# A change to a kernel

A Trainium2 kernel in Tile. Each change is traced through the code before it is run; then its result is given, and at the end why.

## The inputs

From the reference program:

~~~python
kernel_name = 'mk_recurrent_d1_jaxref_r4_cca3bb'
_drawn_inputs = setup_inputs
def setup_inputs(seed: int=0):
    np.random.seed(seed)
    _w = jnp.asarray
    def _L0_attn_setup():
        import jax, jax.numpy as jnp
        import numpy as np
        BATCH, SEQ, D_MODEL, N_HEADS, D_HEAD = (2, 512, 512, 16, 128)
        ATTN_SCALE = np.sqrt(D_HEAD).astype(np.float32)
        IGNORE = jnp.float32(-100000.0)
        key = jax.random.key(seed)
        ks = jax.random.split(key, 5)
        init = 1.0 / np.sqrt(D_MODEL)
        return {'x': jax.random.normal(ks[0], (BATCH, SEQ, D_MODEL), jnp.float32), 'W_Q': jax.random.normal(ks[1], (N_HEADS, D_MODEL, D_HEAD), jnp.float32) * init, 'W_K': jax.random.normal(ks[2], (N_HEADS, D_MODEL, D_HEAD), jnp.float32) * init, 'W_V': jax.random.normal(ks[3], (N_HEADS, D_MODEL, D_HEAD), jnp.float32) * init, 'W_O': jax.random.normal(ks[4], (N_HEADS, D_HEAD, D_MODEL), jnp.float32) * init, 'b_Q': jnp.zeros((N_HEADS, D_HEAD), jnp.float32), 'b_K': jnp.zeros((N_HEADS, D_HEAD), jnp.float32), 'b_V': jnp.zeros((N_HEADS, D_HEAD), jnp.float32), 'b_O': jnp.zeros((D_MODEL,), jnp.float32)}
    _L0_attn_in = _L0_attn_setup()
    def _L0_ffn_setup():
        import jax, jax.numpy as jnp
        import numpy as np
        HIDDEN = 512
        INTER = 1408
        B, S = (2, 512)
        def _ternary(key, shape):
            return jax.random.randint(key, shape, -1, 2).astype(jnp.float32)
        key = jax.random.key(seed)
        ks = jax.random.split(key, 7)
        x = jax.random.normal(ks[0], (B, S, HIDDEN), dtype=jnp.float32)
        gate_w = _ternary(ks[1], (INTER, HIDDEN))
        up_w = _ternary(ks[2], (INTER, HIDDEN))
        down_w = _ternary(ks[3], (HIDDEN, INTER))
        gate_s = jax.random.uniform(ks[4], (INTER,), minval=0.01, maxval=0.1, dtype=jnp.float32)
        up_s = jax.random.uniform(ks[5], (INTER,), minval=0.01, maxval=0.1, dtype=jnp.float32)
        down_s = jax.random.uniform(ks[6], (HIDDEN,), minval=0.01, maxval=0.1, dtype=jnp.float32)
        return {'x': x, 'gate_w': gate_w, 'up_w': up_w, 'down_w': down_w, 'gate_s': gate_s, 'up_s': up_s, 'down_s': down_s}
    _L0_ffn_in = _L0_ffn_setup()
    _d = {'L0_attn_x': _L0_attn_in['x'], 'L0_attn_W_Q': _L0_attn_in['W_Q'], 'L0_attn_W_K': _L0_attn_in['W_K'], 'L0_attn_W_V': _L0_attn_in['W_V'], 'L0_attn_W_O': _L0_attn_in['W_O'], 'L0_attn_b_Q': _L0_attn_in['b_Q'], 'L0_attn_b_K': _L0_attn_in['b_K'], 'L0_attn_b_V': _L0_attn_in['b_V'], 'L0_attn_b_O': _L0_attn_in['b_O'], 'L0_ffn_gate_w': _L0_ffn_in['gate_w'], 'L0_ffn_up_w': _L0_ffn_in['up_w'], 'L0_ffn_down_w': _L0_ffn_in['down_w'], 'L0_ffn_gate_s': _L0_ffn_in['gate_s'], 'L0_ffn_up_s': _L0_ffn_in['up_s'], 'L0_ffn_down_s': _L0_ffn_in['down_s']}
    _x0 = _d['L0_attn_x']
    _d['L0_attn_x'] = jax.random.normal(jax.random.fold_in(jax.random.key(seed), 1), (4, 512, 512), dtype=_x0.dtype)
    del _x0
    return _d
def setup_inputs(seed=0):
    import zlib
    import numpy as np
    out = dict(_drawn_inputs(seed))
    spreads = {'L0_attn_b_Q': (0.0, 0.315),
     'L0_attn_b_K': (0.0, 0.8),
     'L0_attn_b_V': (0.0, 0.1),
     'L0_attn_b_O': (0.0, 0.1)}
    factors = {}
    for name, (base, spread) in spreads.items():
        noise = np.random.default_rng([zlib.crc32(name.encode()), seed]).standard_normal(out[name].shape)
        drawn = base * np.exp(spread * noise) if base else spread * noise
        out[name] = jnp.asarray(drawn.astype(out[name].dtype))
    for name, factor in factors.items():
        out[name] = (out[name] * factor).astype(out[name].dtype)
    return out
~~~

## The kernel

This version passes the check below. Parts that the changes do not touch are left out, as marked.

~~~python
import math
from contextlib import ExitStack
import concourse.bass as bass
import concourse.tile as tile
from concourse import mybir
from concourse.bass import ts
from concourse.masks import make_causal_mask, make_identity
from concourse._compat import with_exitstack
F32 = mybir.dt.float32
F32R = mybir.dt.float32r
I32 = mybir.dt.int32
AF = mybir.ActivationFunctionType
ALU = mybir.AluOpType
AX = mybir.AxisListType
PSUM = bass.MemoryType.PSUM
P = 128
HG = 2
IGNORE = -100000.0
EPS = 1e-5
BIG = 3.0e38
WARM = 20
LINGER = 8
LOW_BITS = (1 << 12) - 1
class Split:
    def __init__(self, hi, lo):
        self.hi, self.lo = hi, lo
    def __getitem__(self, at):
        return Split(self.hi[at], self.lo[at])
    @property
    def hi32(self):
        return self.hi.bitcast(F32)
# ... lines 32 to 47 left out
):
    nc = tc.nc
    B, S, D = x.shape
    H, E = w_o.shape[0], w_o.shape[1]
    NF = gate_w.shape[0]
    ND = D // P
    NT = S // P
    NG = H // HG
    SCALE = 1.0 / math.sqrt(E)
    const = ctx.enter_context(tc.tile_pool(name="const", bufs=1))
    keep = ctx.enter_context(tc.tile_pool(name="keep", bufs=1))
    dram = ctx.enter_context(tc.tile_pool(name="dram", bufs=1, space=bass.MemoryType.DRAM))
    xnT = [
        Split(
            keep.tile([P, ND, S], F32R, name=f"xh{b}", tag=f"xh{b}"),
            keep.tile([P, ND, S], F32R, name=f"xl{b}", tag=f"xl{b}"),
# ... lines 64 to 66 left out
    acc_d = [
        [dram.tile([P, D], F32, name=f"acc{b}_{t}", tag=f"acc{b}_{t}") for t in range(NT)]
        for b in range(B)
    ]
    sum_d = [dram.tile([P, 2 * D], F32, name=f"sum{f}", tag=f"sum{f}") for f in range(NF)]
    def mm3(ps, a, b, first, last):
        nc.tensor.matmul(ps, a.hi, b.lo, start=first, stop=False)
        nc.tensor.matmul(ps, a.hi, b.hi, start=False, stop=False)
        nc.tensor.matmul(ps, a.lo, b.hi, start=False, stop=last)
    def mm3_all(ps, pairs):
        todo = [
            (getattr(a, i), getattr(b, k))
            for i, k in (("hi", "hi"), ("lo", "hi"), ("hi", "lo"))
            for a, b in pairs
        ]
        for n, (l, r) in enumerate(todo):
            nc.tensor.matmul(ps, l, r, start=n == 0, stop=n == len(todo) - 1)
            if side:
                side.pop(0)()
    side = []
    with ExitStack() as at:
        here = at.enter_context(tc.tile_pool(name="here", bufs=1))
        lnp = at.enter_context(tc.tile_pool(name="lnp", bufs=NT))
        small = at.enter_context(tc.tile_pool(name="small", bufs=8))
        rawp = at.enter_context(tc.tile_pool(name="rawp", bufs=4))
        wqkp = at.enter_context(tc.tile_pool(name="wqkp", bufs=2))
        wvop = at.enter_context(tc.tile_pool(name="wvop", bufs=1))
        qkp = at.enter_context(tc.tile_pool(name="qkp", bufs=1))
        vp = at.enter_context(tc.tile_pool(name="vp", bufs=2 * NT))
        pp = at.enter_context(tc.tile_pool(name="pp", bufs=1))
        zp = at.enter_context(tc.tile_pool(name="zp", bufs=HG + 1))
        ap = at.enter_context(tc.tile_pool(name="ap", bufs=4))
        ps_st = at.enter_context(tc.tile_pool(name="ps_st", bufs=3, space=PSUM))
        ps_mm = at.enter_context(tc.tile_pool(name="ps_mm", bufs=5, space=PSUM))
        x_in = {}
        def load_x(b, t):
            xt = lnp.tile([P, D], F32, name="xt", tag="xt")
            nc.sync.dma_start(out=xt, in_=x[b, ts(t, P), :])
            x_in[b, t] = xt
        here.tile([P, 40], F32, name="pad")
        ident = here.tile([P, P], F32, name="ident")
        mask = here.tile([P, S], F32, name="mask")
        eps = here.tile([P, 1], F32, name="eps")
        def load_const(pool, src, shape, name):
            t = pool.tile(shape, F32, name=name)
            nc.gpsimd.dma_start(out=t, in_=src)
            return t
        load_on = [nc.sync]
        def stage(src, name):
            r = rawp.tile([P, D], F32, name=name, tag="raw")
            load_on[0].dma_start(out=r, in_=src)
            return r
        def split_w(dst, raw):
            nc.scalar.copy(dst.hi, raw)
            return lambda on: on.tensor_tensor(dst.lo, raw, dst.hi32, ALU.subtract)
        def flat(s):
            return Split(s.hi.rearrange("p c e -> p (c e)"), s.lo.rearrange("p c e -> p (c e)"))
        def weight(pool, shape, name, tag):
            return Split(
                pool.tile(shape, F32R, name=name + "h", tag=tag + "h"),
                pool.tile(shape, F32R, name=name + "l", tag=tag + "l"),
            )
        wq, wk, wv, wo = {}, {}, {}, {}
        pending = []
        def split_pending(n, on=nc.gpsimd):
            lows = []
            for due, dst, raw in [p for p in pending if p[0] <= n]:
                lows.append(split_w(dst, raw))
                if on is not None:
                    lows[-1](on)
            pending[:] = [p for p in pending if p[0] > n]
            return lows
        def prepare(due, dst, src, name):
            pending.append((due, dst, stage(src, name)))
        def prepare_qk(h, due, due_k=None):
            for d, src, n, when in ((wq, w_q, "wq", due), (wk, w_k, "wk", due_k or due)):
                d[h] = weight(wqkp, [P, ND, E], f"{n}{h}", n)
                prepare(when, flat(d[h]), src[h].rearrange("p c e -> p (c e)"), f"{n}r{h}")
        def prepare_v(g, due):
            both = wvop.tile([P, 2, ND, HG * E], F32R, name=f"wv{g}", tag="wv")
            wv[g] = Split(both[:, 0], both[:, 1])
            wv[g].both = both
            half = ND // 2
            for i in range(2):
                c = slice(i * half, (i + 1) * half)
                src = w_v[g][:, c, :].rearrange("p c e -> p (c e)")
                prepare(due, flat(wv[g][:, c, :]), src, f"wvr{g}_{i}")
        def prepare_o(g, due):
            wo[g] = weight(wvop, [P, HG, D], f"wo{g}", "wo")
            for i in range(HG):
                prepare(due, wo[g][:, i, :], w_o[g * HG + i], f"wor{g}_{i}")
        xn_of, lo_of = {}, {}
        mv_of, ln_of = {}, {}
        def ln_stats(b, tt, only=None, mv=None):
            todo = list(enumerate(tt))
            if only is not None:
                todo = todo[only]
            if mv is None:
                mv = small.tile([P, len(tt), 2], F32, name="mv")
            for k, t in todo:
                st = small.tile([P, 6], F32, name="st")
                nc.vector.bn_stats(out=st, in_=x_in[b, t])
                nc.vector.bn_aggr(out=mv[:, k, :], in_=st)
            mv_of[b, tuple(tt)] = mv
            return mv
        def ln_sd(b, tt):
            mv = mv_of.pop((b, tuple(tt)))
            sd = small.tile([P, len(tt)], F32, name="sd")
            nc.scalar.activation(sd, mv[:, :, 1], AF.Sqrt, bias=eps)
            for k, t in enumerate(tt):
                ln_of[b, t] = mv[:, k, :], sd[:, k : k + 1]
        def table(func):
            nc.scalar.activation(small.tile([P, 1], F32, name="junk"), eps, func)
        def warm_up(n=WARM):
            junk = ps_st.tile([P, NT, P], F32, name="warm", tag="st")
            for k in range(n):
                nc.tensor.transpose(junk[:, k % NT, :], ident, ident)
        def ln_normalize(b, t):
            xt = x_in.pop((b, t))
            mv, sd = ln_of.pop((b, t))
            rstd = small.tile([P, 1], F32, name="rstd")
            nc.vector.reciprocal(rstd, sd)
            xn = lnp.tile([P, D], F32, name="xn")
            nc.vector.tensor_scalar(xn, xt, mv[:, 0:1], rstd, ALU.subtract, ALU.mult)
            xn_of[b, t] = xn
        def ln_transpose(b, t):
            for step in ln_transposes(b, t):
                step()
        def ln_transposes(b, t):
# ... lines 196 to 199 left out
            def step(c):
                if c == 0:
                    tr.append(pool.tile([P, ND, P], F32, name="tr", tag=tag))
                nc.tensor.transpose(tr[0][:, c, :], xn[:, ts(c, P)], ident)
                if c == ND - 1:
                    nc.scalar.copy(to.hi, tr[0])
                    lo_of[b, t] = lambda: nc.vector.tensor_tensor(
                        to.lo, tr[0], to.hi32, ALU.subtract
                    )
            return [lambda c=c: step(c) for c in range(ND)]
        def ln_low(b, t):
            lo_of.pop((b, t))()
        v_of, v_rest = {}, []
        def project_v(g, b, t):
            v = weight(vp, [P, HG * E], f"v{g}_{b}_{t}", "v")
            if g == 0:
                ps = ps_mm.tile([P, HG * E], F32, name="psv", tag="mm")
# ... lines 217 to 219 left out
            else:
                ps = ps_mm.tile([P, 2, HG * E], F32, name="psv", tag="mm")
# ... lines 222 to 230 left out
                if not v_rest:
                    v_rest.append(lnp.tile([P, D], F32, name="v_rest", tag="xn"))
# ... lines 233 to 237 left out
        def project(b, h, w, bias, name, parts=1):
            both = qkp.tile([P, 2, S], F32R, name=name, tag=name)
            q = Split(both[:, 0, :], both[:, 1, :])
            q.both = both
            for k in range(parts):
                at_ = ts(k, S // parts)
                ps = ps_mm.tile([P, S // parts], F32, name="ps" + name, tag="mm")
# ... lines 245 to 251 left out
        PACK = ((3,), (2,), (1, 0))
        Q = 32
        NQ = P // Q
        NS = NT * (NT + 1) // 2
        row = [t * (t + 1) // 2 * P for t in range(NT)]
        slot = [j * NT - j * (j - 1) // 2 for j in range(NT)]
        def softmax(qT, kT, between):
            p = pp.tile([P, NS * P], F32, name="p", tag="p")
            of = [p[:, row[t] : row[t] + (t + 1) * P] for t in range(NT)]
            nmax = {}
            for pack in PACK:
                sc = ps_st.tile([P, S], F32, name="sc", tag="st")
# ... lines 264 to 275 left out
                for t in pack:
                    n = (t + 1) * P
                    add = mask[:, S - n :]
                    if t == 0:
                        add = small.tile([P, P], F32, name="add", bufs=1)
                        nc.vector.tensor_tensor(add, two[:, P:], mask[:, S - P :], ALU.add)
                    nmax[t] = small.tile([P, 1], F32, name="nmax", bufs=8)
# ... lines 283 to 292 left out
            for pack in PACK:
                for t in pack:
                    tot = small.tile([P, 1], F32, name="tot", bufs=8)
                    rtot = small.tile([P, 1], F32, name="rtot", bufs=8)
# ... lines 297 to 304 left out
        def turn_p(of):
            sq = pp.tile([P, NQ, NS, Q], F32, name="sq", tag="sq")
# ... lines 307 to 318 left out
            by_query = dram.tile([NQ, Q, NQ, NS * Q], F32, name="turn", tag="turn", bufs=2)
# ... lines 320 to 323 left out
            raw = pp.tile([P, NQ, NS * Q], F32, name="ptr", tag="ptr", bufs=2)
# ... lines 325 to 329 left out
        def p_split():
            both = pp.tile([P, 2, NS, P], F32R, name="pt", tag="pt")
            pt = Split(both[:, 0], both[:, 1])
            pt.both = both
            return pt
# ... lines 335 to 339 left out
                def dst(part):
                    return part[:, :, k * Q : (k + half) * Q].rearrange(
                        "p s (b i) -> p b s i", i=Q
                    )
# ... lines 344 to 347 left out
        def transpose_p(of):
            pt = p_split()
            pairs = [(j, t) for j in range(NT) for t in range(j, NT)]
            for s0 in range(0, NS, NT):
                n = min(NT, NS - s0)
                tr = ps_st.tile([P, n, P], F32, name="trp", tag="st")
# ... lines 354 to 360 left out
        def attend(h, pt, vs, joined):
            z = ps_mm.tile([P, NT, P], F32, name="z", tag="mm")
# ... lines 363 to 373 left out
            if joined:
                z2 = ps_mm.tile([P, 2, P], F32, name="z2", tag="mm")
# ... lines 376 to 381 left out
            def leave(at_, src):
                nc.scalar.activation(zT.hi[:, at_], src, AF.Identity, bias=bias)
                nc.vector.scalar_tensor_tensor(
                    zT.lo[:, at_], src, bias, zT.hi32[:, at_], ALU.add, ALU.subtract
                )
# ... lines 387 to 390 left out
            rest = small.tile([P, 2, P], F32, name="rest", bufs=1)
# ... lines 392 to 397 left out
        def load_acc(g, b, t, a=None):
            if g > 0:
                if a is None:
                    a = ap.tile([P, D], F32, name="a", tag="a")
                nc.scalar.dma_start(out=a, in_=acc_d[b][t])
                acc_in[b, t] = a
        def project_out(g, b, t, zTs):
            ps = ps_mm.tile([P, D], F32, name="pso", tag="mm")
            for i in range(HG):
                mm3(ps, zTs[i][:, t, :], wo[g][:, i, :], i == 0, i == HG - 1)
            if g == 0:
                a = ap.tile([P, D], F32, name="a", tag="a")
                nc.vector.tensor_tensor(a, ps, bo_bc, ALU.add)
            else:
                a = acc_in.pop((b, t))
                nc.vector.tensor_tensor(a, ps, a, ALU.add)
            nc.sync.dma_start(out=acc_d[b][t], in_=a)
        def small_const():
            t = const.tile([P, 3 * H + 2 * NF], F32, name="consts")
            nc.scalar.dma_start(out=t, in_=consts)
            parts, at_ = [], 0
            for n in (H, H, H, NF, NF):
                parts.append(t[:, at_ : at_ + n])
                at_ += n
            return parts
        bits = here.tile([P, D], I32, name="bits")
        found = []
        def load_look(src, name):
            raw = lnp.tile([P, D], F32, name=name, tag="xt")
            nc.scalar.dma_start(out=raw, in_=src)
            return raw
        def look(*tiles):
            for t in tiles:
                nc.vector.tensor_tensor(bits, bits, t.bitcast(I32), ALU.bitwise_or)
        def chores():
            sums = [lnp.tile([P, D], F32, name=f"sums{k}", tag="xn") for k in range(2)]
# ... lines 434 to 461 left out
        def low_bits():
            nc.vector.tensor_single_scalar(bits, bits, LOW_BITS, ALU.bitwise_and)
            low = here.tile([P, 1], F32, name="low")
            nc.vector.tensor_reduce(low, bits, AX.X, ALU.max)
            return low
        def any_of(low):
            tot = ps_mm.tile([1, 1], F32, name="lows", tag="mm")
            nc.tensor.matmul(tot, low, ones, start=True, stop=True)
            got = const.tile([1, 1], I32, name="inexact")
            nc.vector.tensor_copy(got, tot)
            return got
        with tc.manual_schedule():
# ... lines 474 to 485 left out
            ones = here.tile([P, 1], F32, name="ones")
# ... lines 487 to 536 left out
            def attend_last(before, pt):
                g, b, i = before
                joined = B * HG < heads.index(before) < len(heads) - 3
                zs.setdefault((g, b), []).append(attend(g * HG + i, pt, v_of[g, b], joined))
            for n, (g, b, i) in enumerate(heads):
# ... lines 542 to 551 left out
                def fill(ks):
                    for t in ks:
                        if i == 0 and not (n == 0 and t < 2):
                            project_v(g, b, t)
                        if i == HG - 1 and prev is not None:
                            project_out(*prev, t, zs[prev])
                early = n < HG * HG or nxt is None
                norms = [lambda t=t: ln_normalize(b + 1, t) for t in range(NT)] if ln_next else []
                of = softmax(qT, kT, norms if n > 0 else [])
                if n > 0 and early:
# ... lines 562 to 596 left out
                if nxt is None:
                    a_last = wvop.tile([P, NT, D], F32, name="a_last", tag="wv")
# ... lines 599 to 619 left out
                if ln_next:
                    side.extend([lambda: None] * (2 * ND))
                    for t in range(NT):
                        side.extend(ln_transposes(b + 1, t))
                        side.append(lambda t=t: ln_low(b + 1, t))
                    fill(range(half, NT))
                    while side:
# ... lines 627 to 632 left out
                if not ln_next:
                    fill(range(half, NT))
                before = g, b, i
                if n == len(heads) - 4:
                    assert found
                    low = low_bits()
                if n == len(heads) - 3:
                    inexact = any_of(low)
            last = (NG - 1, B - 1)
            zs[last].append(attend(H - 1, pt, v_of[last], False))
            for t in range(NT):
                project_out(*last, t, zs[last])
            warm_up(LINGER)
    def silu_product(o, pd, c, a, xt):
        nc.vector.tensor_tensor(o[:, c], pd, ds_bc[:, c], ALU.mult)
        nc.scalar.activation(o[:, c], o[:, c], AF.Silu)
        nc.vector.tensor_tensor(o[:, c], o[:, c], a[:, c], ALU.mult)
        nc.vector.tensor_tensor(o[:, c], o[:, c], xt[:, c], ALU.add)
    def ffn_exact():
        with ExitStack() as ff:
            tp = ff.enter_context(tc.tile_pool(name="tp", bufs=1))
            fw = ff.enter_context(tc.tile_pool(name="fw", bufs=3))
            wdp = ff.enter_context(tc.tile_pool(name="wdp", bufs=1))
            hp = ff.enter_context(tc.tile_pool(name="hp", bufs=NF + 1))
            fp = ff.enter_context(tc.tile_pool(name="fp", bufs=2))
            fa = ff.enter_context(tc.tile_pool(name="fa", bufs=3))
            ps_x = ff.enter_context(tc.tile_pool(name="ps_x", bufs=3, space=PSUM))
            ps_y = ff.enter_context(tc.tile_pool(name="ps_y", bufs=1, space=PSUM))
            ps_z = ff.enter_context(tc.tile_pool(name="ps_z", bufs=2, space=PSUM))
            ps_d = ff.enter_context(tc.tile_pool(name="ps_d", bufs=2, space=PSUM))
            N2, D2 = S // 2, ND // 2
            PLAIN = (4, 1, 0, 0)
            blk = [
                [[xnT[b][:, k * D2 : (k + 1) * D2, ts(n, N2)] for n in range(2)] for k in range(2)]
                for b in range(B)
            ]
            first_t = Split(
                tp.tile([P, 3, D2, N2], F32R, name="th"), tp.tile([P, 3, D2, N2], F32R, name="tl")
            )
            t_of = {}
            def sums_of(b):
                (b11, b12), (b21, b22) = blk[b]
                if b < 2:
                    home = first_t
                else:
                    home = Split(
                        *(
                            part.rearrange("p c s -> p (c s)")[:, : 3 * D2 * N2].rearrange(
                                "p (k c s) -> p k c s", k=3, c=D2
                            )
                            for part in (xnT[b - 2].hi, xnT[b - 2].lo)
                        )
                    )
                t1, t2, t4 = (home[:, k] for k in range(3))
                t_of[b] = t1, t2, b12, t4
                p, q = (fp.tile([P, D2, N2], F32, name=n, tag=n, bufs=1) for n in ("tp", "tq"))
                dve = nc.vector.tensor_tensor
                def low(part):
                    return part.lo.bitcast(F32)
                steps = (
                    (p, b12.hi32, b11.hi32, ALU.subtract),
                    (q, low(b12), low(b11), ALU.subtract),
                    (p, p, q, ALU.add),
                    (t1, p),
                    (q, b22.hi32, p, ALU.subtract),
                    (q, q, low(b22), ALU.add),
                    (t1.lo, p, t1.hi32, ALU.subtract),
                    (t2, q),
                    (p, b21.hi32, q, ALU.subtract),
                    (p, p, low(b21), ALU.add),
                    (t2.lo, q, t2.hi32, ALU.subtract),
                    (t4, p),
                    (q, q, b11.hi32, ALU.subtract),
                    (q, q, low(b11), ALU.subtract),
                    (t4.lo, p, t4.hi32, ALU.subtract),
                    (b12, q),
                    (b12.lo, q, b12.hi32, ALU.subtract),
                )
                for o, *of in steps:
                    if len(of) == 1:
                        nc.scalar.copy(o.hi, *of)
                    else:
                        dve(o, *of)
                        yield
            wd, hid = {}, {}
            def load_down(k):
                wd[k] = wdp.tile([P, D], F32R, name=f"wd{k}", tag=f"wd{k}")
                nc.gpsimd.dma_start(out=wd[k], in_=down_w[k])
            def load(src, shape, tag, bufs=None):
                t = fw.tile(shape, F32R, name=tag, tag=tag, **({"bufs": bufs} if bufs else {}))
                nc.gpsimd.dma_start(out=t, in_=src)
                return t
            def product(ps, w, x_, more=False):
                todo = [
                    (w[:, c, :], part[:, c, :])
                    for part in (x_.hi, x_.lo)
                    for c in range(w.shape[1])
                ]
                for k, (l, r) in enumerate(todo):
                    nc.tensor.matmul(
                        ps, l, r, start=not more and k == 0, stop=k == len(todo) - 1,
                        skip_group_check=more,
                    )
            def leave_hid(b, hd):
                s = Split(
                    hp.tile([P, S], F32R, name="hh", tag="hh"),
                    hp.tile([P, S], F32R, name="hl", tag="hl"),
                )
                hid.setdefault(b, []).append(s)
                nc.scalar.copy(s.hi, hd)
                yield
                nc.vector.tensor_tensor(s.lo, hd, s.hi32, ALU.subtract)
            def times(o, up, f, sg):
                nc.vector.scalar_tensor_tensor(
                    o, up, us_sb[:, f : f + 1], sg, ALU.mult, ALU.mult
                )
            def silu(g, f):
                nc.scalar.activation(g, g, AF.Silu, scale=gs_sb[:, f : f + 1])
            def plain(b, f):
                g = load(gate_w[f], [P, ND, P], "wg")
                u1 = load(up_w[f][:, :D2], [P, D2, P], "wu1", 2)
                u2 = load(up_w[f][:, D2:], [P, D2, P], "wu2", 4)
                pg = ps_x.tile([P, S], F32, name="pg", tag="x")
                pu = ps_z.tile([P, S], F32, name="pu", tag="z")
                x_ = xnT[b]
                gated = []
                def gate():
                    product(pg, g, x_)
                    for k in range(2):
                        sg = fp.tile([P, N2], F32, name=f"sg{k}", tag=f"sg{k}")
                        nc.scalar.activation(
                            sg, pg[:, ts(k, N2)], AF.Silu, scale=gs_sb[:, f : f + 1]
                        )
                        gated.append(sg)
                def up():
                    product(pu, u1, x_[:, :D2, :])
                    product(pu, u2, x_[:, D2:, :], True)
                    hd = fp.tile([P, S], F32, name="hd")
                    for k in range(2):
                        times(hd[:, ts(k, N2)], pu[:, ts(k, N2)], f, gated[k])
                    for _ in leave_hid(b, hd):
                        pass
                return [(1, gate), (5, up)]
            def seven(b, f):
                (b11, _), (b21, b22) = blk[b]
                t1, t2, t3, t4 = t_of[b]
                g = load(gate_w[f], [P, ND, P], "wg")
                u2_ = load(up_w[f][:, D2:], [P, D2, P], "wu2", 4)
                s_ = load(sum_d[f][:, : 3 * D2 * P].rearrange("p (c i) -> p c i", i=P),
                          [P, 3 * D2, P], "ws")
                s4 = load(sum_d[f][:, 3 * D2 * P :].rearrange("p (c i) -> p c i", i=P),
                          [P, D2, P], "ws4", 4)
                s1, s2, s3 = (s_[:, k * D2 : (k + 1) * D2] for k in range(3))
                px = ps_x.tile([P, N2], F32, name="px", tag="x")
                pz = ps_z.tile([P, N2], F32, name="pz", tag="z")
                made = {}
                def temp(name):
                    made[name] = fp.tile(
                        [P, N2], F32, name=name, tag=name, bufs=1 if name in ("s1", "u3") else 2
                    )
                    return made[name]
                def plus(o, ps, t):
                    nc.vector.tensor_tensor(temp(o), ps, made[t], ALU.add)
                def at0():
                    product(px, g[:, :D2], b11)
                    nc.scalar.copy(temp("s1"), px)
                def at1():
                    py = ps_y.tile([P, N2], F32, name="py", tag="y")
                    product(py, g[:, D2:], b21)
                    plus("sg0", py, "s1")
                def at3():
                    product(px, s2, t2, True)
                    nc.scalar.copy(temp("u2"), px)
                    silu(made["sg0"], f)
                def at5():
                    product(pz, s1, t1)
                def at6():
                    product(px, s3, t3, True)
                    nc.scalar.copy(temp("u3"), px)
                def at8():
                    plus("c22", pz, "u3")
                def at9():
                    product(px, u2_, t4, True)
                    made["hd"] = fp.tile([P, S], F32, name="hd")
                def at10():
                    times(made["hd"][:, :N2], px, f, made["sg0"])
                def at11():
                    product(pz, s4, b22, True)
                    plus("sg1", pz, "u2")
                def at13():
                    silu(made["sg1"], f)
                def at14():
                    times(made["hd"][:, N2:], made["c22"], f, made["sg1"])
                    made["left"] = leave_hid(b, made["hd"])
                def at16():
                    next(made["left"])
                def at17():
                    next(made["left"], None)
                return [
                    (0, at0), (1, at1), (3, at3), (5, at5), (6, at6), (8, at8), (9, at9),
                    (10, at10), (11, at11), (13, at13), (14, at14), (16, at16), (17, at17),
                ]
            tail_in = {}
            def load_tail(b, t):
                a = fa.tile([P, D], F32, name="fa")
                nc.sync.dma_start(out=a, in_=acc_d[b][t])
                xt = fa.tile([P, D], F32, name="fx")
                nc.sync.dma_start(out=xt, in_=x[b, ts(t, P), :])
                tail_in[b, t] = a, xt
            class Down:
                def __init__(self, b, t, c=slice(0, D), store=nc.sync, o=None):
                    self.b, self.t, self.c, self.store = b, t, c, store
                    self.o = fp.tile([P, D], F32, name="o") if o is None else o
                    self.ps = ps_d.tile([P, c.stop - c.start], F32, name="pd", tag="pd")
                def add(self, ff_):
                    for f in ff_:
                        h_ = hid[self.b][f][:, ts(self.t, P)]
                        for part in (h_.hi, h_.lo):
                            nc.tensor.matmul(
                                self.ps, part, wd[f][:, self.c],
                                start=f == 0 and part is h_.hi,
                                stop=f == NF - 1 and part is h_.lo,
                            )
                    return self
                def leave(self, last=True):
                    a, xt = tail_in[self.b, self.t]
                    silu_product(self.o, self.ps, self.c, a, xt)
                    self.store.dma_start(
                        out=out[self.b, ts(self.t, P), self.c], in_=self.o[:, self.c]
                    )
            with tc.manual_schedule():
                events, sums = [], sums_of(0)
                def run(upto):
                    events.sort(key=lambda e: e[0])
                    while events and events[0][0] < upto:
                        events.pop(0)[1]()
                def advance(n=99):
                    for _ in range(n):
                        next(sums, None)
                units = [(b, f) for b in range(B) for f in range(NF)]
                for k, (b, f) in enumerate(units):
                    at_ = 7 * k
                    if b > 0 and f == 1:
                        run(at_)
                        for e in [e for e in events if e[2] == k - 2]:
                            events.remove(e)
                            e[1]()
                        if b == 1:
                            sums = sums_of(b)
                            advance()
                        for t in range(NT):
                            Down(b - 1, t).add(range(NF)).leave()
                            if t + 3 < NT:
                                load_tail(b - 1, t + 3)
                    if f < PLAIN[b]:
                        unit = plain(b, f)
                        if b == 0:
                            advance((6, 3, 2, 1)[f])
                    else:
                        if b == 0 and f == PLAIN[b]:
                            advance()
                        unit = seven(b, f)
                    if b == 0:
                        load_down(f)
                    if 0 < b < B - 1 and f == 2:
                        sums = sums_of(b + 1)
                    if 0 < b < B - 1 and 2 <= f < 9:
                        unit = sorted(
                            unit + [(2, lambda: advance(1)), (5, lambda: advance(1))],
                            key=lambda e: e[0],
                        )
                    events += [(at_ + n, what, k) for n, what in unit]
                    run(at_ + 7)
                    if f == NF - 1:
                        for t in range(3):
                            load_tail(b, t)
                last = B - 1
                n0 = 7 * len(units)
                d0 = Down(last, 0).add(range(0, 4))
                run(n0 + 3)
                d0.add(range(4, 7))
                run(n0 + 5)
                d0.add(range(7, NF - 1))
                run(n0 + 99)
                d1 = Down(last, 1).add(range(NF - 1))
                d0.add([NF - 1]).leave()
                load_tail(last, 3)
                d1.add([NF - 1]).leave()
                Down(last, 2).add(range(NF)).leave()
                h_ = D // 2
                d3 = Down(last, 3, slice(0, h_)).add(range(NF))
                d3.leave()
                Down(last, 3, slice(h_, D), nc.scalar, d3.o).add(range(NF)).leave()
    def ffn(exact):
        with ExitStack() as ff:
            fraw = None if exact else ff.enter_context(tc.tile_pool(name="fraw", bufs=2))
            fw = ff.enter_context(tc.tile_pool(name="fw", bufs=6 if exact else 2))
            wdp = ff.enter_context(tc.tile_pool(name="wdp", bufs=1))
            hp = ff.enter_context(tc.tile_pool(name="hp", bufs=NF + 1))
            fp = ff.enter_context(tc.tile_pool(name="fp", bufs=2))
            fa = ff.enter_context(tc.tile_pool(name="fa", bufs=NT if exact else 2))
            ps_g = ff.enter_context(tc.tile_pool(name="ps_g", bufs=2, space=PSUM))
            ps_d = ff.enter_context(tc.tile_pool(name="ps_d", bufs=2, space=PSUM))
            def fsplit(pool, shape, name, tag):
                return Split(
                    pool.tile(shape, F32R, name=name + "h", tag=tag + "h"),
                    pool.tile(shape, F32R, name=name + "l", tag=tag + "l"),
                )
            def fweight(pool, src, name, tag):
                hi = pool.tile([P, D], F32R, name=name + "h", tag=tag + "h")
                if exact:
                    nc.gpsimd.dma_start(out=hi, in_=src)
                    return Split(hi, None)
                lo = pool.tile([P, D], F32R, name=name + "l", tag=tag + "l")
                raw = fraw.tile([P, D], F32, name="r" + name, tag="fraw")
                nc.sync.dma_start(out=raw, in_=src)
                nc.scalar.copy(hi, raw)
                nc.vector.tensor_tensor(lo, raw, hi.bitcast(F32), ALU.subtract)
                return Split(hi, lo)
            def mm(ps, acts, w, weights_stay, first, last):
                pairs = [(acts.lo, w.hi), (acts.hi, w.hi)]
                if not exact:
                    pairs.append((acts.hi, w.lo))
                for k, (a, b) in enumerate(pairs):
                    l, r = (b, a) if weights_stay else (a, b)
                    nc.tensor.matmul(
                        ps, l, r, start=first and k == 0, stop=last and k == len(pairs) - 1
                    )
            wd, hid = {}, {}
            def gate_up(b, f):
                ps = {}
                ws = {}
                for n, src in (("g", gate_w), ("u", up_w)):
                    ws[n] = fweight(fw, src[f].rearrange("p c i -> p (c i)"), f"w{n}{f}", "w" + n)
                if b == 0 and f >= NF // 2:
                    for k in range(2 * (f - NF // 2), min(NF, 2 * (f - NF // 2 + 1))):
                        wd[k] = fweight(wdp, down_w[k], f"wd{k}", f"wd{k}")
                for n in "gu":
                    ps[n] = ps_g.tile([P, S], F32, name="p" + n, tag="p" + n)
                    w = Split(ws[n].hi.rearrange("p (c i) -> p c i", i=P),
                              None if exact else ws[n].lo.rearrange("p (c i) -> p c i", i=P))
                    for c in range(ND):
                        mm(ps[n], xnT[b][:, c, :],
                           Split(w.hi[:, c, :], None if exact else w.lo[:, c, :]),
                           True, c == 0, c == ND - 1)
                sg = fp.tile([P, S], F32, name="sg")
                nc.scalar.activation(sg, ps["g"], AF.Silu, scale=gs_sb[:, f : f + 1])
                hd = fp.tile([P, S], F32, name="hd")
                nc.vector.scalar_tensor_tensor(
                    hd, ps["u"], us_sb[:, f : f + 1], sg, ALU.mult, ALU.mult
                )
                s = fsplit(hp, [P, S], f"h{f}", "h")
                nc.scalar.copy(s.hi, hd)
                nc.vector.tensor_tensor(s.lo, hd, s.hi32, ALU.subtract)
                hid.setdefault(b, []).append(s)
            tail_in = {}
            def load_tail(b, tt):
                for t in tt:
                    a = fa.tile([P, D], F32, name="fa")
                    nc.sync.dma_start(out=a, in_=acc_d[b][t])
                    xt = fa.tile([P, D], F32, name="fx")
                    nc.sync.dma_start(out=xt, in_=x[b, ts(t, P), :])
                    tail_in[b, t] = a, xt
            def down(b, t, parts=1, store=nc.sync):
                if not exact:
                    load_tail(b, [t])
                a, xt = tail_in.pop((b, t))
                o = fp.tile([P, D], F32, name="o")
                for k in range(parts):
                    c = ts(k, D // parts)
                    pd = ps_d.tile([P, D // parts], F32, name="pd")
                    for f in range(NF):
                        w = Split(wd[f].hi[:, c], None if exact else wd[f].lo[:, c])
                        mm(pd, hid[b][f][:, ts(t, P)], w, False, f == 0, f == NF - 1)
                    nc.vector.tensor_tensor(o[:, c], pd, ds_bc[:, c], ALU.mult)
                    nc.scalar.activation(o[:, c], o[:, c], AF.Silu)
                    nc.vector.tensor_tensor(o[:, c], o[:, c], a[:, c], ALU.mult)
                    nc.vector.tensor_tensor(o[:, c], o[:, c], xt[:, c], ALU.add)
                    (store if k == parts - 1 else nc.sync).dma_start(out=out[b, ts(t, P), c], in_=o[:, c])
            with tc.manual_schedule():
                for b in range(B):
                    for f in range(NF):
                        gate_up(b, f)
                        if f == 0 and b > 0:
                            for t in range(NT):
                                down(b - 1, t)
                    if exact:
                        load_tail(b, range(NT))
                for t in range(NT):
                    down(B - 1, t, *((2, nc.scalar) if t == NT - 1 else ()))
    flag = nc.values_load(inexact, min_val=0, max_val=P * LOW_BITS)
    with tc.If(flag == 0) as cond:
        ffn_exact()
    with cond.Else():
        ffn(False)
def kernel(**inputs):
    import numpy as np
    import concourse.bacc as bacc
    from concourse.bass_utils import run_bass_kernel_spmd
    a = {k: np.asarray(v) for k, v in inputs.items()}
    x = a["L0_attn_x"]
    H, D, E = a["L0_attn_W_Q"].shape
    F = a["L0_ffn_gate_w"].shape[0]
    ND, NF = D // P, F // P
    def by_head(w):
        return w.reshape(H, ND, P, E).transpose(0, 2, 1, 3)
    def by_chunk(w):
        return w.reshape(NF, P, ND, P).transpose(0, 3, 2, 1)
    laid = {
        "x": x,
        "w_q": by_head(a["L0_attn_W_Q"]),
        "w_k": by_head(a["L0_attn_W_K"]),
        "w_v": a["L0_attn_W_V"]
        .reshape(H // HG, HG, ND, P, E)
        .transpose(0, 3, 2, 1, 4)
        .reshape(H // HG, P, ND, HG * E),
        "w_o": a["L0_attn_W_O"],
        "consts": np.concatenate(
            [
                a["L0_attn_b_Q"].T,
                a["L0_attn_b_K"].T,
                a["L0_attn_b_V"].T,
                a["L0_ffn_gate_s"].reshape(NF, P).T,
                a["L0_ffn_up_s"].reshape(NF, P).T,
            ],
            axis=1,
        ),
        "b_o": a["L0_attn_b_O"].reshape(1, D),
        "gate_w": by_chunk(a["L0_ffn_gate_w"]),
        "up_w": by_chunk(a["L0_ffn_up_w"]),
        "down_w": a["L0_ffn_down_w"].T.reshape(NF, P, D),
        "down_s": a["L0_ffn_down_s"].reshape(1, D),
    }
    nc = bacc.Bacc("TRN2", target_bir_lowering=False, num_devices=1)
    arrays, args = {}, []
    for name, v in laid.items():
        v = np.ascontiguousarray(v)
        arrays[f"in_{name}"] = v
        args.append(
            nc.dram_tensor(f"in_{name}", v.shape, mybir.dt.from_np(v.dtype), kind="ExternalInput").ap()
        )
    args.append(nc.dram_tensor("out_0", x.shape, F32, kind="ExternalOutput").ap())
    with tile.TileContext(nc) as tc:
        kernel_body(tc, *args)
    r = run_bass_kernel_spmd(nc, [arrays], core_ids=[0])
    return r.results[0]["out_0"]
~~~

## The check

Each version is built for the chip and then run in the instruction-level simulator with its race detector on. The run must end, and the outputs must be finite and agree with the reference within bounds. A version can fail by a data race, a semaphore race, a deadlock, NaN or inf, wrong values, a read of memory that it has not written, or a refusal by the build. The simulator fills memory that was never written with NaN and refuses most reads of bytes that still belong to an earlier tile. Tile gives a tile its slot at its first write; tiles of one tag take their slots in the order in which the code first writes them, while other ready work may be reordered; a deadlock over slots is found when the kernel is built.

## Change 1, to the kernel above

~~~diff
--- before.py
+++ after.py
@@ -830,7 +830,7 @@
                     next(made["left"], None)
                 return [
                     (0, at0), (1, at1), (3, at3), (5, at5), (6, at6), (8, at8), (9, at9),
-                    (10, at10), (11, at11), (13, at13), (14, at14), (16, at16), (17, at17),
+                    (10, at10), (11, at11), (13.5, at13), (15.5, at14), (17.5, at16), (19, at17),
                 ]
             tail_in = {}
             def load_tail(b, t):
@@ -898,7 +898,7 @@
                         sums = sums_of(b + 1)
                     if 0 < b < B - 1 and 2 <= f < 9:
                         unit = sorted(
-                            unit + [(2, lambda: advance(1)), (5, lambda: advance(1))],
+                            unit + [(2.5, lambda: advance(1)), (5.5, lambda: advance(1))],
                             key=lambda e: e[0],
                         )
                     events += [(at_ + n, what, k) for n, what in unit]
~~~

### Trace

1. Hunk 1, in `seven`: the last four ticks go from 13, 14, 16, 17 to 13.5, 15.5, 17.5, 19. This moves `silu(sg1)`, the second `times` into `hd`, the `hh` copy and the `hl` subtract. Tags touched are `sg1`, `c22`, `hd`, `hh`, `hl`. Hunk 2: two `advance(1)` events go from 2, 5 to 2.5, 5.5, touching `tp`, `tq` and the `xnT` halves that `sums_of` writes.

2. Sizes: x is (4, 512, 512), so B=4, NT=4; 1408/128 gives NF=11; `units` has 44 entries and `n0 = 7 * len(units)` is 308. `run(upto)` executes only events with `events[0][0] < upto`, a strict test, after a stable sort.

3. Hunk 2 first: does the generator still finish? It has 13 yields, and units f=2..8 give 14 advances. The latest is at offset 5.5, inside `run(at_ + 7)` of the same unit, so `sums` is exhausted well before the next batch reads `t_of`. The writes to `b12` and `home` stay within the units they were in. Nothing changes there.

4. Steady state of the slots, unit k against k+2 (two buffers, 14 ticks apart). `sg1`: written at 11, last read 15.5, reused at 25. `c22`: written at 8, read 15.5, reused at 22. `hd`: written at 10, last read 19, reused at 24. Each last read is emitted before the reuse.

5. Transition from batch 0 to batch 1, unit 11 being plain (`PLAIN` gives 1). `hd` is first written by unit 9 at 73, unit 10 at 80, unit 11 at 77+5=82. Unit 11 reuses unit 9's slot; is unit 9's `at17` emitted first? It is at 63+19=82, a tie. Unit 9's event already stands in the list when unit 11's is appended, and the stable sort keeps it ahead. For `sg1`, the order is 67, 74, 78 (unit 11), 81 (unit 10); unit 10 reuses unit 9's slot, last read at 78.5, before 81. The tie resolves well.

6. The forced drain at f=1: `e[2] == k - 2`. For k=12, `run(84)` does unit 10's `at13` at 83.5, then the drain runs `at14`, `at16`, `at17` in sorted order. Unit k-3 is not drained, but its last offset 19 is below 21: unit 9 ended at 82, and for k=23 unit 20 ends at 140+19=159, below 161. So every `hid[b - 1]` is complete before its `Down`, and the `hh`/`hl` order of units 9, 11, 10 is kept.

7. The tail for batch 3, where the drain is done by constants. Unit for f is 33+f: f=6 starts at 273, f=7 at 280, f=8 at 287, f=9 at 294, f=10 at 301. The loop ends with `run(308)`. `Down(last, 0).add(range(0, 4))` needs f up to 3: done. After `run(n0 + 3)`, `add(range(4, 7))` needs f=6, whose `at17` is at 292: done.

8. After `run(n0 + 5)`, that is `run(313)`, `d0.add(range(7, NF - 1))` reads f=7, 8, 9. f=7 ends at 299 and f=8 at 306. For f=9, `at16` is at 311.5 and runs: it makes both tiles, appends them to `hid[3]` and writes `s.hi`. Its `at17` is at 294+19=313, and 313 < 313 is false, so it stays in the list. Before the change it stood at 311 and ran.

9. Consequence: `add` walks `for part in (h_.hi, h_.lo)` and issues `nc.tensor.matmul(self.ps, part, ...)` on `hid[3][9].lo`. The only writer, `nc.vector.tensor_tensor(s.lo, hd, s.hi32, ALU.subtract)`, is emitted later, by `run(n0 + 99)`. Dependencies follow the emitted accesses, so no edge can make this read wait for a later write. The `hl` tile has not had its first write, so it owns no slot; whatever bytes back it are not its own.

10. Could an index error come first? No: `hid[3]` holds ten entries after 311.5, so `hid[3][9]` exists. The remaining work, `d1.add(range(NF - 1))` and f=10, follows `run(407)` and is whole.

11. Weighing: the slot rings, the tie at 82 and the forced drains hold, but the strict bound at 313 leaves f=9's low half unwritten when `d0` reads it, on every schedule. The forecast is a read of a tile that was never written. A refusal by the build or wrong values are less likely forms of the same fault.

Verdict before the run: it reads memory that it has not written, or goes out of bounds (chance of passing: 4 in 100).

### Result

The version read memory that it had not written, or went out of bounds.

~~~text
RuntimeError: Attempt to read data for sbuf tensor hl_14907 (id: 2675) accessed memory that's potentially conflicting with
  - hl_14057 (line 739, id: 2507)
~~~

## Trying a fix

Steps 8 and 9 found it: `hl_14907`, likely f=9's low half, has no write when `d0` reads it, and its bytes conflict with `hl_14057`, line 739. The bound must exceed 313; raising `run(n0 + 5)` keeps every new tick, and step 7's bound is safe.

~~~diff
--- before.py
+++ after.py
@@ -912,5 +912,5 @@
                 run(n0 + 3)
                 d0.add(range(4, 7))
-                run(n0 + 5)
+                run(n0 + 6)
                 d0.add(range(7, NF - 1))
                 run(n0 + 99)
~~~

With `run(314)`, the event at 313 runs, so `hl` is written before `d0.add(range(7, NF - 1))` reads it. Nothing else moves: f=10 has `at11` at 312, already run, and `at13` at 314.5, still held for `run(n0 + 99)`. No tile or space is added. The `hd` tie at 82 is emitted in the safe order. The remaining risk is a fault elsewhere in the moved ticks, which the slot counts make unlikely. Chance of passing: 94 in 100.

The patched version passed the check.

The run confirms that with f=9's `at17` emitted before `d0.add(range(7, NF - 1))` the version passes; the patched version was not run on a chip. The patch cures the fault: the matmul now has a writer to wait for. It gives up no moved tick and no overlap that the product could have kept. The two hunks passed together, so neither is proven alone. Ending `at17` at 18.5 would be another place to mend.

## Why change 1 failed

Conflicting accesses are ordered as the code emits them, and Tile gives a tile its slot at its first write, so every writer must be emitted before its reader. The code's strict `events[0][0] < upto` sets that order here. Before the change 311 < 313 protected the read. A chip would be harmed: no wait can reach a write emitted later, so the product could use another tile's low part. The size of that error is not run.

The trace in hindsight. Step 8 decided it, with 294+19=313 failing the strict test against 308+5; step 9 turned this into a read of `hl` before its only writer. The recounts hold: 13 yields against 14 advances, the tie at 82 in step 5, 83.5 and 159 in step 6, and 292, 299 and 306 in steps 7 and 8. These steps do not rest on left-out lines. The patched version keeps the moved ticks and the tie at 82, so its pass supports steps 3 to 6 in the simulator. Step 11's "never written" and the message's conflict with an earlier `hl` tile describe the same read, made before the tile's first write.

To carry over. When event ticks in a hand-scheduled list are moved, recompute every constant bound that drains the list, such as `run(n0 + 5)`, with its strict comparison, and check that every write whose data a read after it needs has been emitted by then.
